# A change to a kernel

A Trainium2 kernel in raw Bass. Each change is traced through the code before it is run; then its result is given, and at the end why.

## The inputs

From the reference program:

~~~python
kernel_name = 'mk_prb_d1_jaxref_r8_8adad0'
~~~

The reference program's inputs, by name, type and shape:

~~~text
L0_attn_x: float32 [2, 1024, 256]
L0_attn_Wq_sem: float32 [256, 512]
L0_attn_Wk_sem: float32 [256, 128]
L0_attn_Wq_geo: float32 [256, 512]
L0_attn_Wk_geo: float32 [256, 128]
L0_attn_Wv: float32 [256, 256]
L0_attn_Wo: float32 [1024, 256]
L0_attn_logit_scale: float32 [16]
L0_ffn_router_w: float32 [16, 256]
L0_ffn_expert_bias: float32 [16]
L0_ffn_gate_proj: float32 [16, 256, 224]
L0_ffn_up_proj: float32 [16, 256, 224]
L0_ffn_down_proj: float32 [16, 224, 256]
~~~

## The kernel

This version passes the check below. Parts that the changes do not touch are left out, as marked.

~~~python
from contextlib import ExitStack
import concourse.bass as bass
from concourse import mybir
F32 = mybir.dt.float32
F32R = mybir.dt.float32r
BF16 = mybir.dt.bfloat16
I32 = mybir.dt.int32
U32 = mybir.dt.uint32
ALU = mybir.AluOpType
ACT = mybir.ActivationFunctionType
AX = mybir.AxisListType
P = 128
NB, T, D = 2, 1024, 256
N = NB * T
TB = T // P
NT = N // P
DC = D // P
H, HKV, DS, DV = 16, 4, 32, 64
RH = DS // 2
G = H // HKV
KD = HKV * DS
MB, LW = 64, 128
NBLK = (T - LW) // MB
NKEY = NBLK + LW
HK = H * NBLK
HALF = HK // 2
E, K, I = 16, 4, 224
IH = I // 2
NS = N * K // P + E - 1
NROW = N * K
EPS = 1e-5
NEG = -1e9
SCALE = 1.0 / float(DS) ** 0.5
DMA = 16
WGU, WDN = DC * 2 * I, 2 * D
WHL = WGU + WDN
REMOTE = TB - 1
EARLY = E - 2 * (REMOTE - 1)
GROUPS, GT = 4, 4
UNITS = NB * HKV
CHUNK = NT * K // UNITS
def columns(*parts):
    at, out = 0, {}
    for name, n in parts:
        out[name] = (at, n)
        at += n
    return out, at
CK, NCK = columns(("ident", P), ("cos", TB * RH), ("sin", TB * DS), ("hide", TB * NBLK), ("any", TB), ("more", TB), ("even", TB))
CA, NCA = columns(("below", P), ("pool", 2), ("iota_e", E), ("iota_j", NS), ("iota_p", P), ("column", NT * K), ("row", 1), ("trash", NS),
                  ("pad_row", 1), ("carry", E * NT))
CC, NCC = columns(("heads", H), ("pair", 2), ("quad", G), ("hide_l", NKEY), ("copies", HKV * P))
def build(nc, x, wq_sem, wk_sem, wq_geo, wk_geo, wv, wo, logit_scale, router_w, expert_bias, gate, up, down,
# ... lines 53 to 55 left out
    xn_d = nc.dram_tensor("xn_rows", (N + P, D), F32, kind="Internal").ap()
    part_d = nc.dram_tensor("attended_rows", (N, D), F32, kind="Internal").ap()
    y_d = nc.dram_tensor("expert_rows", (NROW + NS * P, D), F32, kind="Internal").ap()
    ds = bass.ds
    ctx = ExitStack()
    with ctx:
        base = (nc.sbuf_base + 63) // 64 * 64
        class Region:
            def __init__(self, start, size):
                self.start, self.at, self.end = start, start, start + size
            def take(self, name, shape, dtype=F32):
                size = 2 if dtype == BF16 else 4
                for n in shape[1:]:
                    size *= n
                size = (size + 31) // 32 * 32
                assert self.at + size <= self.end, (name, self.at + size - self.end)
                t = nc.alloc_sbuf_tensor_at(name, list(shape), dtype, offset=self.at)
                self.at += size
                return t
        class Spans:
            def __init__(self, *regions):
                self.regions = regions
            def room(self, size):
                return next(r for r in self.regions if r.at + size <= r.end)
            def take(self, name, shape, dtype=F32):
                size = 4
                for n in shape[1:]:
                    size *= n
                return self.room((size + 31) // 32 * 32).take(name, shape, dtype)
            def block(self, size):
                r = self.room(size)
                r.at += size
                return r.at - size
        KEEP, ATT = 3808, 16384
        LOOP = 229368 // 32 * 32 - base - E * 2 * WHL * 4 - KEEP - ATT
        ctx.enter_context(nc.sbuf_tensor("arena", [P, (229368 - base) // 128 * 32], F32))
# ... lines 92 to 142 left out
        S_SIZE = 26112
# ... lines 144 to 220 left out
        bank = [ctx.enter_context(nc.psum_tensor(f"bank{n}", [P, 512], F32)) for n in range(8)]
        def const(t, table, name):
            at, n = table[name]
            return t[:, at:at + n]
# ... lines 225 to 227 left out
        def sem(name):
            return ctx.enter_context(nc.semaphore(name))
        def several(name, n=2):
            return [sem(f"{name}{p}") for p in range(n)]
# ... lines 232 to 243 left out
        wqT_ready, wrep_ready = sem("wqT_ready"), sem("wrep_ready")
        diagonals_ready = sem("diagonals_ready")
        set_done, set_kept = sem("set_done"), sem("set_kept")
        l_q, l_qs, l_qsT, l_rope, l_qt, l_qT = (sem("l_" + n) for n in ("q_done", "qs_done", "qsT_ready", "roped", "q_turned", "qT_ready"))
        l_read = sem("l_s_read")
        l_s, l_max, l_ex, l_p, l_t, l_pT, l_pv, l_osb = (
            sem("l_" + n) for n in ("s_done", "max_ready", "exp_ready", "p_ready", "turned", "pT_ready", "pv_done", "o_ready"))
        l_ot, l_oT, l_pt, l_prT, l_o = (sem("l_" + n) for n in ("o_turned", "oT_ready", "p_turned", "prT_ready", "all_done"))
        lx_in = sem("lx_in")
        xc_in, xr_in = several("xc_in"), several("xr_in")
        c_xt, c_xT, c_q, c_rope, c_qt, c_qT, c_s, c_d, c_ex, c_p, c_pt, c_pT, c_o, c_out, c_stored, c_rot, c_masked, c_max = (
            several("c_" + n) for n in ("x_turned", "xT_ready", "q_done", "roped", "q_turned", "qT_ready", "s_done", "d_ready", "exp_ready",
                                        "p_ready", "p_turned", "pT_ready", "o_done", "out_ready", "out_stored", "rotated", "masked", "max_ready"))
        c_sum, c_all, c_rec = sem("c_sum_ready"), sem("c_all_ready"), sem("c_rec_ready")
        gathered, scattered = several("gathered", 4), several("scattered", 4)
        in_idx, out_idx, x_turned, xh_ready, xl_ready, gu_done, sg_ready = (
            sem(n) for n in ("in_idx", "out_idx", "x_turned", "xh_ready", "xl_ready", "gu_done", "sg_ready"))
        av_ready, av_turned, ah_ready, al_ready, y_done, y_ready = (
            sem(n) for n in ("av_ready", "av_turned", "ah_ready", "al_ready", "y_done", "y_ready"))
        part_in, yv_in, total_ready, t_link, out_stored = sem("part_in"), several("yv_in", 4), several("total_ready", 4), several("t_link"), sem("out_stored")
        block = ctx.enter_context(nc.Block())
        L_BANKS = (1, 2, 3, 5)
        def rows(dram, t, n=1):
            return dram[ds(t * P, n * P), :]
        def of_expert(w, e):
            width = WGU if w in (wgu, wgu_h, wgu_l) else WDN
            return w[:, ds(e * width, width)]
        def load_expert(eng, e, arrived):
            gate_v = gate.rearrange("e (c p) n -> p e c n", p=P)
            up_v = up.rearrange("e (c p) n -> p e c n", p=P)
            down_v = down.rearrange("e (c p) n -> p e c n", p=IH)
            gu = of_expert(wgu, e).rearrange("p (c n) -> p c n", c=DC)
            dn = of_expert(wdn, e).rearrange("p (c n) -> p c n", c=2)
            eng.dma_start(gu[:, :, 0:I], gate_v[:, ds(e, 1), :, :].rearrange("p o c n -> p (o c) n")).then_inc(arrived, DMA)
            eng.dma_start(gu[:, :, I:2 * I], up_v[:, ds(e, 1), :, :].rearrange("p o c n -> p (o c) n")).then_inc(arrived, DMA)
            eng.dma_start(dn, down_v[:, ds(e, 1), :, :].rearrange("p o c n -> p (o c) n")).then_inc(arrived, DMA)
        class Pair:
            def __init__(self, i, off=0, counts=None):
                self.i, self.off, self.counts = i, off, counts
            @property
            def number(self):
                return self.i + self.off
            @property
            def par(self):
                return self.off % 2
            @property
            def first(self):
                return self.counts is None and self.off == 0
            def more(self, k):
                return Pair(self.i, self.off + k, self.counts)
            @property
            def exists(self):
                return self.counts is not None or 0 <= self.off < REMOTE
            def count(self, k):
                return self.counts[self.off + k] if self.counts else self.off + k
        def pairs(eng, body, lo, hi):
            body(Pair(0, 0))
            with eng.Fori(0, (REMOTE - 3) // 2) as r:
                counts = {v: eng.to_reg(2 * r + v) for v in range(1 + lo, 3 + hi)}
                for off in (1, 2):
                    body(Pair(2 * r, off, counts))
            for off in range(REMOTE - 2, REMOTE):
                body(Pair(0, off))
        ROUND = 8
        class Tile:
            def __init__(self, i, r, counts=None):
                self.i, self.r, self.counts = i, r, counts
            def __add__(self, d):
                return Tile(self.i, self.r + d, self.counts)
            @property
            def exists(self):
                return self.r >= 0 and (self.counts is not None or self.r < NS)
            @property
            def number(self):
                return self.i * ROUND + self.r
            @property
            def place(self):
                return self.r % 4
            @property
            def par(self):
                return self.r % 2
            @property
            def done(self):
                return self.counts[0][self.r + 1] if self.counts else self.r + 1
            def first_there(self):
                return self.counts is None and self.r < 4
            def dmas(self, more=0):
                lap = self.r // 4 + more
                return self.counts[1][lap] if self.counts else lap * DMA
        def steps(eng, step, rounds, tiles, laps):
            for r in range(-2, ROUND + 1):
                step(Tile(0, r))
            with eng.Fori(1, rounds) as i:
                counts = ({v: eng.to_reg(ROUND * i + v) for v in range(tiles[0], tiles[1] + ROUND)},
                          {v: eng.to_reg((ROUND // 4 * i + v) * DMA) for v in laps})
                for r in range(1, ROUND + 1):
                    step(Tile(i, r, counts))
            for r in range(ROUND * rounds + 1, NS + 1):
                step(Tile(0, r))
        @block.sync
        def _(sp):
            x_v = x.rearrange("b (t p) d -> p b t d", p=P)
            for q in range(GROUPS):
                for b in range(NB):
                    sp.dma_start(x_all[:, 2 * q:2 * q + 2, b, :], x_v[:, b, 2 * q:2 * q + 2, :]).then_inc(x_in[q], DMA)
            by_chunk = lambda w: w.rearrange("(c p) n -> p c n", p=P)
            sp.dma_start(rw[:, :], router_w).then_inc(const_in, DMA)
            sp.dma_start(ck[:, :], const_k).then_inc(const_in, DMA)
            sp.dma_start(wkr[:, :, 0:KD], by_chunk(wk_geo)).then_inc(const_in, DMA)
            sp.dma_start(ca[:, :], const_a).then_inc(const_in, DMA)
            sp.dma_start(wks[:, :, :], by_chunk(wk_sem)).then_inc(kv_in, DMA)
            sp.dma_start(wv_s[:, :, :], by_chunk(wv)).then_inc(kv_in, DMA)
            sp.dma_start(lscale[:, :], logit_scale.rearrange("(a h) -> a h", a=1).to_broadcast([P, H])).then_inc(kv_in, DMA)
            sp.dma_start(cc[:, :], const_c).then_inc(kv_in, DMA)
            sp.dma_start(ebias[:, :], expert_bias.rearrange("(a e) -> a e", a=1).to_broadcast([P, E])).then_inc(kv_in, DMA)
            sp.dma_start(wqs[:, :, :], by_chunk(wq_sem)).then_inc(q_in, DMA)
            sp.dma_start(wqg[:, :, :], by_chunk(wq_geo)).then_inc(q_in, DMA)
            sp.dma_start(wo_s[:, :, :], wo.rearrange("(c p) n -> p c n", p=P)).then_inc(q_in, DMA)
            sp.wait_ge(zeros_ready, 1)
            sp.dma_start(xn_d[N:N + P, :], zero[:, :]).then_inc(zero_stored, DMA)
            for q in range(GROUPS):
                sp.wait_ge(xn_ready, GT * (q + 1))
                sp.dma_start(xn_d[q * GT * P:(q + 1) * GT * P, :].rearrange("(s p) d -> p s d", p=P), xnb[q % 2][:, :, :]).then_inc(xn_stored[q % 2], DMA)
            for u in range(NB):
                sp.dma_start(xr[u][:, :], rows(x_rows, u * TB + REMOTE)).then_inc(lx_in, DMA)
            with sp.Fori(0, EARLY) as e:
                load_expert(sp, e, w_early)
            for u in range(NB):
                sp.wait_ge(c_out[u], 1)
                sp.dma_start(part_d[(2 * REMOTE + u) * P:(2 * REMOTE + u + 1) * P, :], xr[u][:, :]).then_inc(c_stored[u], DMA)
            def load_normalised(i, n=None):
                for u in range(NB):
                    if n is not None:
                        sp.wait_ge(c_xt[u], n)
                    sp.dma_start(xc[u][:, :], rows(xn_d, 2 * i + u)).then_inc(xc_in[u], DMA)
            def load_residual(i):
                for u in range(NB):
                    sp.wait_ge(c_stored[u], (i + 1) * DMA)
                    sp.dma_start(xr[u][:, :], rows(x_rows, u * TB + i)).then_inc(xr_in[u], DMA)
            def store_sum(i):
                for u in range(NB):
                    sp.wait_ge(c_out[u], i + 2)
                    sp.dma_start(rows(part_d, 2 * i + u), xr[u][:, :]).then_inc(c_stored[u], DMA)
            def load_pair(i):
                for s in range(2):
                    load_expert(sp, EARLY + 2 * i + s, w_late)
# ... lines 390 to 417 left out
            def load_choices(i, s):
                sp.dma_start(yv[s][:, :, :], y_v[:, ds((4 * i + s) * K, K), :]).then_inc(yv_in[s], DMA)
# ... lines 420 to 427 left out
        def _(gp):
            nc.gpsimd.memset(zero[:, :], 0.0).then_inc(zeros_ready, 1)
            nc.gpsimd.memset(vb[:, :, :, :], 0.0).then_inc(zeros_ready, 1)
            def split_low(e):
                gp.wait_ge(w_hi, e + 1)
                nc.gpsimd.tensor_tensor(of_expert(wgu_l, e), of_expert(wgu, e), of_expert(wgu_h, e).bitcast(F32), ALU.subtract)
                nc.gpsimd.tensor_tensor(of_expert(wdn_l, e), of_expert(wdn, e), of_expert(wdn_h, e).bitcast(F32), ALU.subtract).then_inc(w_lo, 1)
# ... lines 435 to 438 left out
            AHEAD = 6
            def gather(s, row_numbers, turned):
                gp.wait_ge(zero_stored, DMA)
                gp.wait_ge(in_idx, row_numbers)
                if turned is not None:
                    gp.wait_ge(x_turned, turned)
                gp.indirect_dma_start(xg[s][:, :], None, xn_d, bass.IndirectOffsetOnAxis(idx_in[s][:, 0:1], 0)).then_inc(gathered[s], DMA)
            def scatter(s, n):
                gp.wait_ge(lists_ready, 1)
                gp.wait_ge(out_idx, n)
                gp.wait_ge(y_ready, n)
                gp.indirect_dma_start(y_d, bass.IndirectOffsetOnAxis(idx_out[s][:, 0:1], 0), ysb[s][:, :], None).then_inc(scattered[s], DMA)
            for t in range(AHEAD):
                gather(t % 4, t + 1, t - 3 if t >= 4 else None)
            LAPS = (NS - AHEAD) // 4
            with gp.Fori(0, LAPS) as i:
                count = [gp.to_reg(4 * i + v) for v in range(1, AHEAD + 5)]
                for r in range(4):
                    gather((r + AHEAD) % 4, count[r + AHEAD], count[r + AHEAD - 4])
# ... lines 458 to 463 left out
        def _(act):
# ... lines 465 to 496 left out
            for n in range(2 * HKV):
                g = n % HKV
                act.wait_ge(rep_done, n + 1)
                nc.scalar.activation((rep_s if n < HKV else rep_g)[:, g, :, :], bank[(5, 6, 2, 3)[n % 4]][:, 0:NB * NKEY].rearrange("p (b k) -> p b k", b=NB),
                                     ACT.Copy, scale=hscale[:, g:g + 1]).then_inc(rep_kept, 1)
            for b in range(NB):
# ... lines 503 to 511 left out
            def split_high(e):
                nc.scalar.copy(of_expert(wgu_h, e), of_expert(wgu, e))
                nc.scalar.copy(of_expert(wdn_h, e), of_expert(wdn, e)).then_inc(w_hi, 1)
# ... lines 515 to 520 left out
            def l_exp(n):
                q = n % 2
                act.wait_ge(l_max, n + 1)
                if n >= 2:
                    act.wait_ge(l_t, n - 1)
                    act.wait_ge(l_p, n - 1)
                for h in range(G):
                    last = nc.scalar.activation(lex[q][:, h, :], l2[q][:, h, :], ACT.Exp, bias=lneg[q][:, h:h + 1], accum_out=lsum[q][:, h:h + 1])
                last.then_inc(l_ex, 1)
            def l_keep(n):
                act.wait_ge(l_t, n + 1)
                if n >= 2:
                    act.wait_ge(l_pv, n - 1)
                nc.scalar.copy(lpT[n % 2][:, :, :], bank[6][:, :].rearrange("p (h n) -> p h n", h=G)).then_inc(l_pT, 1)
# ... lines 535 to 543 left out
                act.wait_ge(l_ot, u + 1)
                for m in range(2):
                    last = nc.scalar.copy(oT[u][:, 4 * m:4 * m + 4, :], bank[((1, 2), (3, 5))[u][m]][:, :].rearrange("p (h n) -> p h n", h=4))
                last.then_inc(l_oT, 1)
                act.wait_ge(l_pt, u + 1)
                nc.scalar.copy(prT[u][0:HALF, 0, :], bank[(6, 4)[u]][0:HALF, 0:P])
                nc.scalar.copy(prT[u][:, 1, :], bank[(6, 4)[u]][0:HALF + 1, P:D]).then_inc(l_prT, 1)
            def x_keep(u, t):
                act.wait_ge(c_xt[u], t.count(1))
                nc.scalar.copy(xcT[u][t.par][:, :, :], bank[u][:, 0:D].rearrange("p (c n) -> p c n", c=DC)).then_inc(c_xT[u], 1)
            def p_keep(u, t):
                act.wait_ge(c_pt[u], t.count(1))
                nc.scalar.copy(prT[u][0:HALF, 0, :], bank[u][0:HALF, D:D + P])
                nc.scalar.copy(prT[u][:, 1, :], bank[u][0:HALF + 1, D + P:2 * D]).then_inc(c_pT[u], 1)
            def attention_act(t):
                for u in range(NB):
                    act.wait_ge(c_qt[u], t.count(1))
                    nc.scalar.copy(qrT[u][:, :, :], bank[4 + u][:, :].rearrange("p (g n) -> p g n", g=HKV)).then_inc(c_qT[u], 1)
                pair_left = t.counts is not None or t.off < REMOTE - 1
                if pair_left:
                    act.wait_ge(w_late, (t.number + 1) * 6 * DMA)
                    split_high(EARLY + 2 * t.number)
                if not t.first:
                    for u in range(NB):
                        p_keep(u, t.more(-1))
                for u in range(NB):
                    act.wait_ge(c_d[u], t.count(1))
                    nc.scalar.activation(pr[u][:, 0:HK], pr[u][:, 0:HK], ACT.Exp).then_inc(c_ex[u], 1)
                    if u == 0 and pair_left:
                        split_high(EARLY + 1 + 2 * t.number)
                if t.more(2).exists:
                    for u in range(NB):
                        x_keep(u, t.more(2))
            for n in range(2):
                for u in range(NB):
                    x_keep(u, Pair(0, n))
            pairs(act, attention_act, 0, 3)
            for u in range(NB):
                p_keep(u, Pair(0, REMOTE - 1))
            def step(j):
                t = j + 2
                if t.exists:
                    act.wait_ge(x_turned, t.done)
                    nc.scalar.copy(xh[t.par][:, :, :], bank[t.par][:, 0:D].rearrange("p (c n) -> p c n", c=DC)).then_inc(xh_ready, 1)
                t = j + 1
                if t.exists:
                    act.wait_ge(gu_done, t.done)
                    nc.scalar.activation(sg[t.par][:, :], bank[2 + t.par][:, 0:I], ACT.Silu).then_inc(sg_ready, 1)
                t = j
                if t.exists:
                    act.wait_ge(av_turned, t.done)
                    nc.scalar.copy(ah[t.par][:, :, :], bank[4 + t.par][0:IH, 0:2 * P].rearrange("p (c n) -> p c n", c=2)).then_inc(ah_ready, 1)
                if j.counts is None and j.r == 0:
                    for u in range(NB):
                        act.wait_ge(c_stored[u], TB * DMA)
                t = j + -1
                if t.exists:
                    act.wait_ge(y_done, t.done)
                    if not t.first_there():
                        act.wait_ge(scattered[t.place], t.dmas())
                    nc.scalar.copy(ysb[t.place][:, :], bank[6 + t.par][:, 0:D]).then_inc(y_ready, 1)
            steps(act, step, (NS - 3) // ROUND, (1, 4), (0, 1))
            with act.Fori(0, NT // 4) as i:
                for s in range(4):
                    act.wait_ge(total_ready[s], i + 1)
                    act.dma_start(rows(out_rows, (s % 2) * TB + 2 * i + s // 2), total[:, :, :].rearrange("p t d -> p (t d)")[:, ds((4 * i + s) * D, D)]).then_inc(out_stored, DMA)
        @block.vector
        def _(dve):
            count = [0]
            def link(ins):
                count[0] += 1
                ins.then_inc(dve_step, 1)
                dve.wait_ge(dve_step, count[0])
            for q in range(GROUPS):
                dve.wait_ge(x_in[q], NB * DMA)
                for t in range(2 * q, 2 * q + 2):
                    for b in range(NB):
                        last = nc.vector.bn_stats(stats[:, NB * t + b, :], x_all[:, t, b, :])
            link(last)
            dve.wait_ge(rw_t, 1)
            nc.vector.tensor_copy(wkr[:, :, KD:KD + E], bank[6][:, 0:DC * E].rearrange("p (c n) -> p c n", c=DC)).then_inc(rwT_ready, 1)
            link(nc.vector.tensor_tensor(dif[:, :], stats[:, :, 1], stats[:, :, 4], ALU.subtract))
            nc.vector.tensor_tensor(mean[:, :], stats[:, :, 1], stats[:, :, 4], ALU.add)
            nc.vector.tensor_tensor(var[:, :], stats[:, :, 2], stats[:, :, 5], ALU.add)
            link(nc.vector.tensor_tensor(tmp[:, :], dif[:, :], dif[:, :], ALU.mult))
            link(nc.vector.tensor_scalar(var[:, :], var[:, :], 1.0 / D, EPS, ALU.mult, ALU.add))
            nc.vector.scalar_tensor_tensor(var[:, :], tmp[:, :], 0.25, var[:, :], ALU.mult, ALU.add).then_inc(var_ready, 1)
            link(nc.vector.tensor_scalar(mean[:, :], mean[:, :], 0.5, None, ALU.mult))
            dve.wait_ge(var_ready, 1)
            dve.wait_ge(std_ready, 1)
            link(nc.vector.reciprocal(rstd[:, :], tmp[:, :]))
            link(nc.vector.tensor_tensor(dif[:, :], rstd[:, :], rstd[:, :], ALU.mult))
            link(nc.vector.tensor_tensor(dif[:, :], dif[:, :], var[:, :], ALU.mult))
            link(nc.vector.tensor_scalar(dif[:, :], dif[:, :], -0.5, 1.5, ALU.mult, ALU.add))
            link(nc.vector.tensor_tensor(rstd[:, :], rstd[:, :], dif[:, :], ALU.mult))
            def normalise(q):
                h = q % 2
                if q >= 2:
                    dve.wait_ge(xn_turned, 2 * q - 2)
                    dve.wait_ge(xn_stored[h], DMA)
                for s in range(GT):
                    z = q * GT + s
                    nc.vector.tensor_scalar(xnb[h][:, s, :], x_all[:, z // NB, z % NB, :], mean[:, z:z + 1], rstd[:, z:z + 1],
                                            ALU.subtract, ALU.mult).then_inc(xn_ready, 1)
            def over_heads(v, n):
                return v.rearrange("p (o d) -> p o d", o=1).to_broadcast([P, n, RH])
# ... lines 650 to 729 left out
            for b in range(NB):
                for g in range(HKV):
                    n = 2 * g if g >= 2 else 8 + 2 * g
                    last = nc.vector.tensor_copy(vb[:, b, n:n + 2, HALF:HALF + 1], vsum[:, b, g:g + 1].rearrange("p (o n) -> p o n", o=1).to_broadcast([P, 2, 1]))
            last.then_inc(diagonals_ready, 1)
# ... lines 735 to 762 left out
            def rope_q(raw_bank, u, t):
                raw = raw_bank[:, :].rearrange("p (g h d) -> p g h d", g=H, h=2)
                t2 = q2[:, :].rearrange("p (g h d) -> p g h d", g=H, h=2)
                co = cos[:, ds(t * RH, RH)].rearrange("p (o d) -> p o d", o=1).to_broadcast([P, 2 * H, RH])
                nc.vector.tensor_tensor(q1[u][:, :].rearrange("p (g d) -> p g d", d=RH), raw_bank[:, :].rearrange("p (g d) -> p g d", d=RH), co, ALU.mult)
                for half in range(2):
                    sn = sin[:, ds(t * DS + half * RH, RH)].rearrange("p (o d) -> p o d", o=1).to_broadcast([P, H, RH])
                    last = nc.vector.tensor_tensor(t2[:, :, half, :], raw[:, :, 1 - half, :], sn, ALU.mult)
                return last
            def rope_sum(u, done):
                nc.vector.tensor_tensor(q1[u][:, :], q1[u][:, :], q2[:, :], ALU.add).then_inc(done, 1)
            def over_keys(v, n=H, k=NBLK):
                return v.rearrange("p (h o) -> p h o", o=1).to_broadcast([P, n, k])
# ... lines 776 to 782 left out
            def l_scores(n):
                q = n % 2
                dve.wait_ge(l_s, n + 1)
                if n >= 2:
                    dve.wait_ge(l_ex, n - 1)
                for h in range(G):
                    last = nc.vector.tensor_tensor(l2[q][:, h, :], bank[L_BANKS[h]][:, 0:NKEY], hide_l, ALU.add)
                last.then_inc(l_read, 1)
                dve.wait_ge(l_read, n + 1)
                link(nc.vector.tensor_reduce(lmax[q][:, :], l2[q][:, :, :], axis=AX.X, op=ALU.max))
                nc.vector.tensor_scalar(lneg[q][:, :], lmax[q][:, :], -1.0, None, ALU.mult).then_inc(l_max, 1)
            def l_probabilities(n):
                q, u, g = n % 2, n // HKV, n % HKV
                dve.wait_ge(l_ex, n + 1)
                link(nc.vector.reciprocal(lrec[n % 4][:, :], lsum[q][:, :]))
                nc.vector.tensor_tensor(pr[u][:, g * G * NBLK:(g + 1) * G * NBLK].rearrange("p (h k) -> p h k", h=G),
                                        lex[q][:, :, 0:NBLK], over_keys(lrec[n % 4][:, :], G, NBLK), ALU.mult).then_inc(l_p, 1)
            def l_values(n):
                q, u, g = n % 2, n // HKV, n % HKV
                dve.wait_ge(l_pv, n + 1)
                nc.vector.tensor_tensor(osb[u][:, g * G * DV:(g + 1) * G * DV].rearrange("p (h d) -> p h d", h=G),
                                        bank[(7, 4)[q]][:, 0:D].rearrange("p (h d) -> p h d", h=G),
                                        over_keys(lrec[n % 4][:, :], G, DV), ALU.mult).then_inc(l_osb, 1)
            def onehot_rows(n):
                if n >= 2:
                    dve.wait_ge(pair_used, n - 1)
                cols = slice(n * CHUNK, (n + 1) * CHUNK)
                j = onehot_j[n % 2]
                def each(v, width, o="p (c o) -> p c o"):
                    return v.rearrange(o, o=1).to_broadcast([P, CHUNK, width])
                link(nc.vector.tensor_tensor(j[:, :, 0, :], each(iota_j, NS, "p (o r) -> p o r"), each(jf[:, cols], NS), ALU.is_equal))
                nc.vector.tensor_tensor(onehot_p[n % 2][:, :, :], each(iota_p, P, "p (o r) -> p o r"), each(rf[:, cols], P), ALU.is_equal)
                link(nc.vector.tensor_scalar(j[:, :, 1, :], j[:, :, 0, :], const(ca, CA, "row"), None, ALU.mult))
                nc.vector.tensor_tensor(j[:, :, 0, :], j[:, :, 0, :], each(column[:, cols], NS), ALU.mult).then_inc(pair_ready, 1)
# ... lines 817 to 846 left out
            def heads_of(v):
                return v[:, 0:HK].rearrange("p (h k) -> p h k", h=H)
            def rope(u, t):
                dve.wait_ge(c_q[u], t.count(1))
                if not t.first:
                    dve.wait_ge(c_qt[u], t.count(0))
                if u or not t.first:
                    dve.wait_ge(c_rope[1 - u], t.count(u))
                rope_q(bank[2 + u], u, t.number).then_inc(c_rot[u], 1)
                dve.wait_ge(c_rot[u], t.count(1))
                rope_sum(u, c_rope[u])
            def shifted(u, t):
                dve.wait_ge(c_s[u], t.count(1))
                if not t.first:
                    dve.wait_ge(c_pt[u], t.count(0))
                nc.vector.scalar_tensor_tensor(
                    heads_of(pr[u]), bank[6 + u][:, 0:HK].rearrange("p (h k) -> p h k", h=H), any_key[:, ds(t.number, 1)],
                    hide[:, ds(t.number * NBLK, NBLK)].rearrange("p (o k) -> p o k", o=1).to_broadcast([P, H, NBLK]), ALU.mult, ALU.add).then_inc(c_masked[u], 1)
                dve.wait_ge(c_masked[u], t.count(1))
                nc.vector.tensor_reduce(smax[u][:, :], heads_of(pr[u]), axis=AX.X, op=ALU.max).then_inc(c_max[u], 1)
                nc.vector.tensor_copy(pr[u][:, HK:HK + 1], even[:, ds(t.number, 1)])
                dve.wait_ge(c_max[u], t.count(1))
                nc.vector.tensor_tensor(heads_of(pr[u]), heads_of(pr[u]), over_keys(smax[u][:, :]), ALU.subtract).then_inc(c_d[u], 1)
            def row_sum(u, t):
                dve.wait_ge(c_ex[u], t.count(1))
                nc.vector.tensor_reduce(ssum[:, u, :], heads_of(pr[u]), axis=AX.X, op=ALU.add).then_inc(c_sum, 1)
            def probabilities(t):
                dve.wait_ge(c_sum, 2 * t.number + 2)
                if t.first:
                    nc.vector.tensor_scalar(ssum[:, :, :], ssum[:, :, :], more[:, 0:1], None, ALU.add).then_inc(c_all, 1)
                    dve.wait_ge(c_all, 1)
                nc.vector.reciprocal(srec[:, :, :], ssum[:, :, :]).then_inc(c_rec, 1)
                dve.wait_ge(c_rec, t.count(1))
                for u in range(NB):
                    nc.vector.tensor_tensor(heads_of(pr[u]), heads_of(pr[u]), over_keys(srec[:, u, :]), ALU.mult).then_inc(c_p[u], 1)
            def attended(u, t):
                dve.wait_ge(c_o[u], t.count(1))
                dve.wait_ge(xr_in[u], (t.number + 1) * DMA)
                nc.vector.tensor_tensor(xr[u][:, :], bank[4 + u][:, 0:D], xr[u][:, :], ALU.add).then_inc(c_out[u], 1)
            def attention(t):
                for u in range(NB):
                    if t.more(1).exists:
                        rope(u, t.more(1))
                    shifted(u, t)
                row_sum(0, t)
                if not t.first:
                    for u in range(NB):
                        attended(u, t.more(-1))
                row_sum(1, t)
                probabilities(t)
            for u in range(NB):
                rope(u, Pair(0, 0))
            pairs(dve, attention, 0, 2)
            for u in range(NB):
                attended(u, Pair(0, REMOTE - 1))
            def rows_in(t):
                if not t.first_there():
                    dve.wait_ge(gathered[t.place], t.dmas())
                nc.vector.tensor_scalar(idx_in[t.place][:, :], tok_i[:, ds(t.number, 1)], 0.0, None, ALU.add).then_inc(in_idx, 1)
            def step(j):
                t = j + 2
                if t.exists:
                    dve.wait_ge(xh_ready, t.done)
                    nc.vector.tensor_tensor(xl[t.par][:, :, :], bank[t.par][:, 0:D].rearrange("p (c n) -> p c n", c=DC),
                                            xh[t.par][:, :, :].bitcast(F32), ALU.subtract).then_inc(xl_ready, 1)
                t = j + 6
                if t.exists:
                    rows_in(t)
                t = j + 1
                if t.exists:
                    dve.wait_ge(sg_ready, t.done)
                    nc.vector.tensor_tensor(av[t.par][:, :], bank[2 + t.par][:, I:2 * I], sg[t.par][:, :], ALU.mult).then_inc(av_ready, 1)
                t = j
                if t.exists:
                    dve.wait_ge(ah_ready, t.done)
                    nc.vector.tensor_tensor(al[t.par][:, :, :], bank[4 + t.par][0:IH, 0:2 * P].rearrange("p (c n) -> p c n", c=2),
                                            ah[t.par][:, :, :].bitcast(F32), ALU.subtract).then_inc(al_ready, 1)
                t = j + -1
                if t.exists:
                    if not t.first_there():
                        dve.wait_ge(scattered[t.place], t.dmas())
                    nc.vector.tensor_scalar(idx_out[t.place][:, :], dest_i[:, ds(t.number, 1)], 0.0, None, ALU.add).then_inc(out_idx, 1)
            for r in range(4):
                rows_in(Tile(0, r))
            steps(dve, step, (NS - 7) // ROUND, (2, 5), (0, 1, 2, 3))
            w_all = weight[:, :, :].rearrange("p t k -> p (t k)")
            dve.wait_ge(part_in, DMA)
            with dve.Fori(0, NT // 4) as i:
                for s0 in (0, 2):
                    for k in range(K):
                        for s in (s0, s0 + 1):
                            z = 4 * i + s
                            if k == 0:
                                dve.wait_ge(yv_in[s], (i + 1) * DMA)
                            else:
                                dve.wait_ge(t_link[s % 2], (2 * i + s // 2) * (K - 1) + k)
                            o = total[:, :, :].rearrange("p t d -> p (t d)")[:, ds(z * D, D)]
                            acc = part[:, :, :].rearrange("p t d -> p (t d)")[:, ds(z * D, D)] if k == 0 else o
                            ins = nc.vector.scalar_tensor_tensor(o, yv[s][:, k, :], w_all[:, ds(z * K + k, 1)], acc, ALU.mult, ALU.add)
                            ins.then_inc(t_link[s % 2] if k < K - 1 else total_ready[s], 1)
        @block.tensor
        def _(pe):
            def mm(o, lhsT, rhs, start, stop):
                return nc.tensor.matmul(o, lhsT, rhs, start=start, stop=stop)
            pe.wait_ge(const_in, 4 * DMA)
            for c in range(DC):
                last = nc.tensor.transpose(bank[6][:, c * E:(c + 1) * E], rw[:, c * P:(c + 1) * P], ident[0:E, 0:E])
            last.then_inc(rw_t, 1)
            pe.wait_ge(rwT_ready, 1)
            def turn(t):
                if t >= 3:
                    pe.wait_ge(xT_ready, t - 2)
                for b in range(NB):
                    pe.wait_ge(xn_ready, NB * t + b + 1)
                    for c in range(DC):
                        at = b * D + c * P
                        last = nc.tensor.transpose(bank[t % 3][:, at:at + P], xnb[t // 2 % 2][:, t % 2 * NB + b, c * P:(c + 1) * P], ident)
                last.then_inc(xn_turned, 1)
            def project(t):
                pe.wait_ge(xT_ready, t + 1)
                if t >= 4:
                    pe.wait_ge(rope_done, t - 3)
                for b in range(NB):
                    for c in range(DC):
                        last = mm(bank[3 + t % 4][:, b * (KD + E):(b + 1) * (KD + E)], xT[t // 2 % 2][:, t % 2 * NB + b, c, :], wkr[:, c, :], c == 0, c == DC - 1)
                last.then_inc(k_raw, 1)
            def block_means(t):
                pe.wait_ge(rope_done, t + 1)
                for b in range(NB):
                    at = b * 2 * TB + 2 * t
                    last = mm(bank[7][:, at:at + 2], rope1[t // 2 % 2][:, t % 2, b, :], pool2, True, True)
                last.then_inc(pooled, 1)
            turn(0)
# ... lines 980 to 1002 left out
            for n in range(2 * HKV):
# ... lines 1004 to 1009 left out
                if n < HKV:
                    for c in range(DC):
                        last = mm(o, wk_rep[:, c, g, :, :].rearrange("p h d -> p (h d)"), x_keys[:, c, :, :].rearrange("p b k -> p (b k)"), c == 0, c == DC - 1)
                else:
                    last = mm(o, copies[:, g * P:(g + 1) * P], kgeo_t[:, :, :].rearrange("p b k -> p (b k)"), True, True)
                last.then_inc(rep_done, 1)
            for g in range(HKV):
# ... lines 1017 to 1023 left out
            sel_v = sel[:, :, :].rearrange("p t e -> p (t e)")
            mm(bank[4][:, NT * E:2 * NT * E], below, sel_v, True, True)
            mm(bank[0][:, 0:NT * E], ones[:, :], sel_v, True, True).then_inc(ranked, 1)
            pe.wait_ge(diagonals_ready, 1)
            pe.wait_ge(rep_kept, 2 * HKV)
            for b in range(NB):
                for c in range(DC):
                    for g in range(HKV):
                        at = c * HK + g * G * NBLK
                        last = mm(bank[5 + b][:, at:at + G * NBLK], wqT[:, g, c * P:(c + 1) * P],
                                  bd_s[:, b, g, :, :].rearrange("p h k -> p (h k)"), True, True)
                last.then_inc(set_done, 1)
            pe.wait_ge(diagonals_ready, 3)
# ... lines 1037 to 1058 left out
            def turn_queries(o, u):
                for g in range(HKV):
                    last = nc.tensor.transpose(o[:, g * P:(g + 1) * P], q1[u][:, g * P:(g + 1) * P], ident)
                return last
# ... lines 1063 to 1065 left out
            def l_score(n):
                u, g = n // HKV, n % HKV
                if n == 0:
                    pe.wait_ge(l_qT, NB)
                    pe.wait_ge(l_qsT, NB)
                else:
                    pe.wait_ge(l_read, n)
                for h in range(G):
                    o = bank[L_BANKS[h]][:, 0:NKEY]
                    own = slice(h * DS, (h + 1) * DS)
                    mm(o, qrT[u][own, g, :], rep_g[own, g, u, :], True, False)
                    last = mm(o, qsT[u][own, g, :], rep_s[own, g, u, :], False, True)
                last.then_inc(l_s, 1)
            def invert(n):
                pe.wait_ge(pair_ready, n + 1)
                for m in range(CHUNK):
                    last = mm(bank[0][:, 0:2 * NS], onehot_p[n % 2][:, m, :], onehot_j[n % 2][:, m, :, :].rearrange("p d j -> p (d j)"), n == 0 and m == 0, n == UNITS - 1 and m == CHUNK - 1)
                last.then_inc(pair_used if n < UNITS - 1 else inverse_done, 1)
            def l_turn(n):
                pe.wait_ge(l_ex, n + 1)
                if n >= 1:
                    pe.wait_ge(l_pT, n)
                for h in range(G):
                    last = nc.tensor.transpose(bank[6][:, h * P:(h + 1) * P], lex[n % 2][:, h, NBLK:NKEY], ident)
                last.then_inc(l_t, 1)
            def l_value(n):
                u, g = n // HKV, n % HKV
                pe.wait_ge(l_pT, n + 1)
                if n >= 2:
                    pe.wait_ge(l_osb, n - 1)
                for h in range(G):
                    last = mm(bank[(7, 4)[n % 2]][:, h * DV:(h + 1) * DV], lpT[n % 2][:, h, :], vloc[:, u, g * DV:(g + 1) * DV], True, True)
                last.then_inc(l_pv, 1)
            l_score(0)
# ... lines 1100 to 1117 left out
            for u in range(NB):
                o = bank[(7, 1)[u]][:, 0:D]
                pe.wait_ge(l_oT, u + 1)
                for n in range(8):
                    mm(o, oT[u][:, n, :], wo_s[:, n, :], n == 0, False)
                pe.wait_ge(l_prT, u + 1)
                mm(o, prT[u][0:HALF, 0, :], vw[0:HALF, u, 0, :], False, False)
                mm(o, prT[u][:, 1, :], vw[:, u, 1, :], False, True).then_inc(l_o, 1)
            def x_turn(u, t):
                pe.wait_ge(xc_in[u], (t.number + 1) * DMA)
                for c in range(DC):
                    last = nc.tensor.transpose(bank[u][:, c * P:(c + 1) * P], xc[u][:, c * P:(c + 1) * P], ident)
                last.then_inc(c_xt[u], 1)
            def q_project(u, t):
                pe.wait_ge(c_xT[u], t.count(1))
                for c in range(DC):
                    last = mm(bank[2 + u][:, :], xcT[u][t.par][:, c, :], wqg[:, c, :], c == 0, c == DC - 1)
                last.then_inc(c_q[u], 1)
            def q_turn(u, t):
                pe.wait_ge(c_rope[u], t.count(1))
                if not t.first:
                    pe.wait_ge(c_out[u], t.count(0))
                turn_queries(bank[4 + u], u).then_inc(c_qt[u], 1)
            def score(u, t):
                pe.wait_ge(c_qT[u], t.count(1))
                if not t.first:
                    pe.wait_ge(c_d[u], t.count(0))
                for c in range(DC):
                    mm(bank[6 + u][:, 0:HK], xcT[u][t.par][:, c, :], asem[:, u, c, :], c == 0, False)
                for g in range(HKV):
                    last = mm(bank[6 + u][:, g * G * NBLK:(g + 1) * G * NBLK], qrT[u][:, g, :], bd_g[:, u, g, :, :].rearrange("p h k -> p (h k)"),
                              False, g == HKV - 1)
                last.then_inc(c_s[u], 1)
            def p_turn(u, t):
                pe.wait_ge(c_p[u], t.count(1))
                if t.more(2).exists:
                    pe.wait_ge(c_xT[u], t.count(3))
                nc.tensor.transpose(bank[u][0:HALF, D:D + P], pr[u][:, 0:HALF], ident)
                nc.tensor.transpose(bank[u][0:HALF + 1, D + P:2 * D], pr[u][:, HALF:HK + 1], ident).then_inc(c_pt[u], 1)
            def attend(u, t):
                pe.wait_ge(c_pT[u], t.count(1))
                o = bank[4 + u][:, 0:D]
                mm(o, prT[u][0:HALF, 0, :], vw[0:HALF, u, 0, :], True, False)
                mm(o, prT[u][:, 1, :], vw[:, u, 1, :], False, True).then_inc(c_o[u], 1)
            def attention_pe(t):
                for u in range(NB):
                    q_turn(u, t)
                for u in range(NB):
                    if t.more(1).exists:
                        q_project(u, t.more(1))
                    score(u, t)
                    if u == 0 and not t.first:
                        for v in range(NB):
                            p_turn(v, t.more(-1))
                if not t.first:
                    for u in range(NB):
                        attend(u, t.more(-1))
                if t.more(2).exists:
                    for u in range(NB):
                        x_turn(u, t.more(2))
            pe.wait_ge(lists_ready, 1)
            pe.wait_ge(l_prT, NB)
            for u in range(NB):
                pe.wait_ge(c_out[u], 1)
            for u in range(NB):
                x_turn(u, Pair(0, 0))
            for u in range(NB):
                q_project(u, Pair(0, 0))
            for u in range(NB):
                x_turn(u, Pair(0, 1))
            pairs(pe, attention_pe, 0, 3)
            for u in range(NB):
                p_turn(u, Pair(0, REMOTE - 1))
            for u in range(NB):
                attend(u, Pair(0, REMOTE - 1))
            pe.wait_ge(w_lo, E)
            for u in range(NB):
                pe.wait_ge(c_out[u], TB)
            def three(o, hi, lo, w_hi_, w_lo_, e, width):
                for c in range(2):
                    cols = ds((e * 2 + c) * width, width)
                    mm(o, hi[:, c, :], w_hi_[:, cols], c == 0, False)
                    mm(o, hi[:, c, :], w_lo_[:, cols], False, False)
                    last = mm(o, lo[:, c, :], w_hi_[:, cols], False, c == 1)
                return last
            known = {}
            def expert(t):
                if t.counts is None or t.r < 2 or t.r not in known:
                    e = pe.value_load(te_i[0:1, ds(t.number, 1)], min_val=0, max_val=E - 1)
                    if t.counts is None:
                        return e
                    known[t.r] = e
                return known[t.r]
            def step(j):
                t = j + 2
                if t.exists:
                    pe.wait_ge(gathered[t.place], t.dmas(1))
                    for c in range(DC):
                        last = nc.tensor.transpose(bank[t.par][:, c * P:(c + 1) * P], xg[t.place][:, c * P:(c + 1) * P], ident)
                    last.then_inc(x_turned, 1)
                t = j + 1
                if t.exists:
                    e = expert(t)
                    pe.wait_ge(xl_ready, t.done)
                    three(bank[2 + t.par][:, 0:2 * I], xh[t.par], xl[t.par], wgu_h, wgu_l, e, 2 * I).then_inc(gu_done, 1)
                t = j
                if t.exists:
                    pe.wait_ge(av_ready, t.done)
                    for c in range(2):
                        last = nc.tensor.transpose(bank[4 + t.par][0:IH, c * P:(c + 1) * P], av[t.par][:, c * IH:(c + 1) * IH], ident)
                    last.then_inc(av_turned, 1)
                t = j + -1
                if t.exists:
                    e = expert(t)
                    pe.wait_ge(al_ready, t.done)
                    three(bank[6 + t.par][:, 0:D], ah[t.par], al[t.par], wdn_h, wdn_l, e, D).then_inc(y_done, 1)
            steps(pe, step, (NS - 3) // ROUND, (1, 4), (1, 2, 3))
def constants():
    import numpy as np
    f = np.float32
    p = np.arange(P)
    k, a, c = (np.zeros((P, n), f) for n in (NCK, NCA, NCC))
    def put(m, table, name, v):
        at, n = table[name]
        m[:, at:at + n] = np.asarray(v, f).reshape(P, n)
    inv = (1.0 / np.power(f(10000.0), np.arange(0, DS, 2, dtype=f) / f(DS))).astype(f)
    ang = (np.arange(T, dtype=f)[:, None] * inv).astype(f)
    cos, sin = np.cos(ang).astype(f), np.sin(ang).astype(f)
    tiles = lambda v: v.reshape(TB, P, -1).transpose(1, 0, 2)
    pos = np.arange(TB)[:, None] * P + p[None, :]
    see = (np.arange(NBLK) * MB + MB - 1)[None, None, :] <= pos[:, :, None]
    none = pos.T < MB - 1
    put(k, CK, "ident", np.eye(P))
    put(k, CK, "cos", tiles(cos))
    put(k, CK, "sin", tiles(np.concatenate([-sin, sin], 1)))
    put(k, CK, "hide", np.where(see, 0.0, NEG).transpose(1, 0, 2))
    put(k, CK, "any", ~none)
    put(k, CK, "more", none * LW)
    put(k, CK, "even", none / f(NKEY))
    put(a, CA, "below", p[:, None] < p[None, :])
    put(a, CA, "pool", np.stack([p < MB, p >= MB], 1) / f(MB))
    put(a, CA, "iota_e", np.tile(np.arange(E), (P, 1)))
    put(a, CA, "iota_j", np.tile(np.arange(NS), (P, 1)))
    put(a, CA, "iota_p", np.tile(p, (P, 1)))
    put(a, CA, "column", np.tile(np.arange(NT * K), (P, 1)))
    put(a, CA, "row", p + 1)
    put(a, CA, "trash", NROW + 1 + np.arange(NS)[None, :] * P + p[:, None])
    put(a, CA, "pad_row", N * K + p)
    put(a, CA, "carry", np.tile(np.arange(NT) > 0, (P, E)))
    put(c, CC, "heads", (p[:, None] // DS == np.arange(H)[None, :] % G) * f(SCALE))
    put(c, CC, "pair", p[:, None] // DV == np.arange(2)[None, :])
    put(c, CC, "quad", p[:, None] // DS == np.arange(G)[None, :])
    put(c, CC, "hide_l", np.concatenate([np.zeros((P, NBLK)), np.where(p[None, :] <= p[:, None], 0.0, NEG)], 1))
    put(c, CC, "copies", np.stack([p[:, None] == g * DS + p[None, :] % DS for g in range(HKV)], 1))
    return k, a, c
INPUTS = ["L0_attn_x", "L0_attn_Wq_sem", "L0_attn_Wk_sem", "L0_attn_Wq_geo", "L0_attn_Wk_geo", "L0_attn_Wv", "L0_attn_Wo",
          "L0_attn_logit_scale", "L0_ffn_router_w", "L0_ffn_expert_bias", "L0_ffn_gate_proj", "L0_ffn_up_proj", "L0_ffn_down_proj"]
def kernel(**inputs):
    import numpy as np
    import concourse.bacc as bacc
    from concourse.bass_utils import run_bass_kernel_spmd
    nc = bacc.Bacc("TRN2", target_bir_lowering=False, num_devices=1, dynamic_dma_scratch_size=8192)
    arrays = {name: np.ascontiguousarray(inputs[name]) for name in INPUTS}
    arrays["const_k"], arrays["const_a"], arrays["const_c"] = constants()
    handles = [nc.dram_tensor(f"in_{name}", a.shape, mybir.dt.from_np(a.dtype), kind="ExternalInput").ap() for name, a in arrays.items()]
    out = nc.dram_tensor("out_rows", (NB, T, D), F32, kind="ExternalOutput").ap()
    build(nc, *handles, out)
    r = run_bass_kernel_spmd(nc, [{f"in_{name}": a for name, a in arrays.items()}], core_ids=[0])
    return r.results[0]["out_rows"]
~~~

## The check

Each version is built for the chip and then run in the instruction-level simulator with its race detector on. The run must end, and the outputs must be finite and agree with the reference within bounds. A version can fail by a data race, a semaphore race, a deadlock, NaN or inf, wrong values, a read of memory that it has not written, or a refusal by the build. The simulator fills memory that was never written with NaN and refuses most reads of bytes that still belong to an earlier tile.

## Change 1, to the kernel above

~~~diff
--- before.py
+++ after.py
@@ -277,6 +277,13 @@
             eng.dma_start(gu[:, :, 0:I], gate_v[:, ds(e, 1), :, :].rearrange("p o c n -> p (o c) n")).then_inc(arrived, DMA)
             eng.dma_start(gu[:, :, I:2 * I], up_v[:, ds(e, 1), :, :].rearrange("p o c n -> p (o c) n")).then_inc(arrived, DMA)
             eng.dma_start(dn, down_v[:, ds(e, 1), :, :].rearrange("p o c n -> p (o c) n")).then_inc(arrived, DMA)
+        class Counts(dict):
+            def __init__(self, eng, a, i, dma=False):
+                super().__init__()
+                self.eng, self.a, self.i, self.dma = eng, a, i, dma
+            def __missing__(self, v):
+                self[v] = self.eng.to_reg((self.a * self.i + v) * DMA if self.dma else self.a * self.i + v)
+                return self[v]
         class Pair:
             def __init__(self, i, off=0, counts=None):
                 self.i, self.off, self.counts = i, off, counts
@@ -296,10 +303,10 @@
                 return self.counts is not None or 0 <= self.off < REMOTE
             def count(self, k):
                 return self.counts[self.off + k] if self.counts else self.off + k
-        def pairs(eng, body, lo, hi):
+        def pairs(eng, body):
             body(Pair(0, 0))
             with eng.Fori(0, (REMOTE - 3) // 2) as r:
-                counts = {v: eng.to_reg(2 * r + v) for v in range(1 + lo, 3 + hi)}
+                counts = Counts(eng, 2, r)
                 for off in (1, 2):
                     body(Pair(2 * r, off, counts))
             for off in range(REMOTE - 2, REMOTE):
@@ -330,12 +337,11 @@
             def dmas(self, more=0):
                 lap = self.r // 4 + more
                 return self.counts[1][lap] if self.counts else lap * DMA
-        def steps(eng, step, rounds, tiles, laps):
+        def steps(eng, step, rounds):
             for r in range(-2, ROUND + 1):
                 step(Tile(0, r))
             with eng.Fori(1, rounds) as i:
-                counts = ({v: eng.to_reg(ROUND * i + v) for v in range(tiles[0], tiles[1] + ROUND)},
-                          {v: eng.to_reg((ROUND // 4 * i + v) * DMA) for v in laps})
+                counts = Counts(eng, ROUND, i), Counts(eng, ROUND // 4, i, True)
                 for r in range(1, ROUND + 1):
                     step(Tile(i, r, counts))
             for r in range(ROUND * rounds + 1, NS + 1):
@@ -577,7 +583,7 @@
             for n in range(2):
                 for u in range(NB):
                     x_keep(u, Pair(0, n))
-            pairs(act, attention_act, 0, 3)
+            pairs(act, attention_act)
             for u in range(NB):
                 p_keep(u, Pair(0, REMOTE - 1))
             def step(j):
@@ -602,7 +608,7 @@
                     if not t.first_there():
                         act.wait_ge(scattered[t.place], t.dmas())
                     nc.scalar.copy(ysb[t.place][:, :], bank[6 + t.par][:, 0:D]).then_inc(y_ready, 1)
-            steps(act, step, (NS - 3) // ROUND, (1, 4), (0, 1))
+            steps(act, step, (NS - 3) // ROUND)
             with act.Fori(0, NT // 4) as i:
                 for s in range(4):
                     act.wait_ge(total_ready[s], i + 1)
@@ -896,7 +902,7 @@
                 probabilities(t)
             for u in range(NB):
                 rope(u, Pair(0, 0))
-            pairs(dve, attention, 0, 2)
+            pairs(dve, attention)
             for u in range(NB):
                 attended(u, Pair(0, REMOTE - 1))
             def rows_in(t):
@@ -928,7 +934,7 @@
                     nc.vector.tensor_scalar(idx_out[t.place][:, :], dest_i[:, ds(t.number, 1)], 0.0, None, ALU.add).then_inc(out_idx, 1)
             for r in range(4):
                 rows_in(Tile(0, r))
-            steps(dve, step, (NS - 7) // ROUND, (2, 5), (0, 1, 2, 3))
+            steps(dve, step, (NS - 7) // ROUND)
             w_all = weight[:, :, :].rearrange("p t k -> p (t k)")
             dve.wait_ge(part_in, DMA)
             with dve.Fori(0, NT // 4) as i:
@@ -1185,7 +1191,7 @@
                 q_project(u, Pair(0, 0))
             for u in range(NB):
                 x_turn(u, Pair(0, 1))
-            pairs(pe, attention_pe, 0, 3)
+            pairs(pe, attention_pe)
             for u in range(NB):
                 p_turn(u, Pair(0, REMOTE - 1))
             for u in range(NB):
@@ -1231,7 +1237,7 @@
                     e = expert(t)
                     pe.wait_ge(al_ready, t.done)
                     three(bank[6 + t.par][:, 0:D], ah[t.par], al[t.par], wdn_h, wdn_l, e, D).then_inc(y_done, 1)
-            steps(pe, step, (NS - 3) // ROUND, (1, 4), (1, 2, 3))
+            steps(pe, step, (NS - 3) // ROUND)
 def constants():
     import numpy as np
     f = np.float32
~~~

### Trace

1. The diff, hunk by hunk.
 - New class `Counts(dict)`: starts empty, and `__missing__` builds `eng.to_reg(...)` on the first subscript of a key.
 - `pairs`: drops `lo, hi`. `counts` becomes `Counts(eng, 2, r)` in place of a dict filled beforehand.
 - `steps`: drops `tiles, laps`. `counts` becomes a tuple of two `Counts`, with multipliers 8 and 2, the second with `dma=True`.
 - Call sites on scalar, vector and tensor: the range arguments go away.
 - No buffer, bank, semaphore name or shape changes. Only the wait values inside the two kinds of `Fori` body can change.

2. Call sites. `pairs(eng, body)` is called for act, dve and pe; `steps(eng, step, rounds)` for the same three, with rounds (NS - 3)//8, (NS - 7)//8, (NS - 3)//8 as before. NS = 2048*4//128 + 15 = 79, so rounds are 9, 9 and 9. The printed calls match the new signatures.

3. `steps`, arithmetic. The old first table was `ROUND * i + v`; the new one is `self.a * self.i + v` with a = 8. The old second table was `(ROUND // 4 * i + v) * DMA`; the new one is `(2*i + v) * DMA`, since the conditional expression applies `* DMA` to the bracket only. At i = 1, `done` for r = 1 subscripts key 2 and gives 10; tile 9 is 0-based, so its completion count is 10. For lap 1 at i = 1 the value is (2+1)*16 = 48. The values agree.

4. `steps`, the selector. `done` reads `self.counts[0][self.r + 1] if self.counts else self.r + 1`. Here `self.counts` is a tuple of two elements, which is truthy whatever the dicts hold. The subscript happens, `__missing__` stores the register, and later uses find it. `dmas` has the same test on the same tuple. Every key reached was in the old range, so the set of registers is no larger. The registers are now computed at first use in the straight-line body, on the same engine, before the wait that uses them. This half holds.

5. `pairs`, arithmetic. The old value was `2 * r + v`; the new is `2*i + v` with i = r. Were it reached, it would be the same number.

6. `pairs`, the selector. `Pair.count` reads `return self.counts[self.off + k] if self.counts else self.off + k`. Question: what is the truth value of `self.counts` here? It is the `Counts` object itself, not a tuple. It defines no `__bool__`, so a dict's truth is its length. `super().__init__()` leaves it with length 0. The first `count` call therefore takes the `else` branch and returns the plain integer `self.off + k`. Nothing is subscripted, so `__missing__` does not run and the dict stays empty for the next call too.
 Does any other line fill it? `first`, `exists` and `pair_left` use `is None` / `is not None`, and `more` only passes the object on. No printed line subscripts a Pair's counts elsewhere. So every `t.count(k)` in the loop body is a constant, while the earlier table was a filled, truthy dict.

7. How many trips? REMOTE = TB - 1 = 7, and `eng.Fori(0, (REMOTE - 3) // 2)` is `Fori(0, 2)`: r = 0 and r = 1. On r = 0, `off + k` equals 2*0 + off + k, so pairs 1 and 2 get the right numbers. On r = 1 the pairs are 3 and 4, whose `number` is 2 + off, but `count(1)` gives 2 and 3 in place of 4 and 5. All these waits are two too low. The epilogue uses `Pair(0, 5)` and `Pair(0, 6)` with `counts` None and is right.

8. Vector queue, r = 1, off = 1, `rope(u, t.more(1))` for pair 4. `rope_q(...)` writes `q1[u]` and `q2`, incrementing `c_rot[u]` to 5. Then `dve.wait_ge(c_rot[u], t.count(1))` waits for 3 instead of 5, already met by earlier pairs. `rope_sum` reads `q1[u]` and `q2` at once. Does the vector queue order this by itself? The Trainium skill states that the drain between Vector instructions does not make a same-engine read-after-write safe without a semaphore. So this read is unordered with the writes just before it, on every schedule.

9. `shifted` for pair 3: `c_masked[u]` is waited at 2 rather than 4, so `tensor_reduce` reads `pr[u]` with no order after the `scalar_tensor_tensor` that writes it. `c_max[u]` and `c_rec` go the same way: the subtract may read `smax` before it is written, and the multiply may read an old `srec`. The `c_sum` wait uses `2 * t.number + 2` and remains right, as do `xr_in`, `xc_in` and `w_late`, which use `number`.

10. Across engines. On pair 3 the tensor queue waits `c_rope[u]` at 2 before `turn_queries(bank[4 + u], u)`; pair 3 needs 4. It may turn `q1[u]` while vector still writes it. `pe.wait_ge(c_out[u], t.count(0))` at 1 rather than 3 lets PE overwrite `bank[4 + u]` while `attended` for an earlier pair still reads it. The Trainium skill says such overlap of two engines in one bank and quadrant is a collision error, not a stall. On scalar, `c_qt`, `c_d` and `c_xt` are equally stale.

11. Could it hang instead? Each stale threshold is lower than the right one, and increments are unchanged, so every wait is met no later than before. Could it be a semaphore race? The counters keep one incrementing place each and are not cleared; the constants simply pass early. The unordered bytes are what is exposed. The left-out lines do not fill a Pair's `Counts`, as far as the printed code shows, and l_score has no part in this.

12. Forecast. The build should accept integer waits. The `steps` half is sound because a tuple is truthy; the `pairs` half never uses its registers. The certain fault, met on trip r = 1, is the vector read-after-write on `q1`, `q2` and `pr`, joined by cross-engine overlaps on `q1` and banks 4 and 5. Wrong values could follow, but the detector should report a data race first.

Verdict before the run: it fails with a data race (chance of passing: 3 in 100).

### Result

The version failed with a data race.

~~~text
RaceCondition: Single-core race (core 0)
READ(q1_0_78) without proper synchronization with prior op WRITE(q1_0_78) which is DVE instruction #397, but this READ is only synchronized with DVE instructions through #393.
Prior Instruction I-2159 : DVE TensorTensor wait:S[c_rotated0]>=4 out=[dt.float32@q1_0_78_set:[[512, 128], [1, 512]]] in=[dt.float32@q1_0_78_set:[[512, 128], [1, 512]], dt.float32@q2_80_set:[[512, 128], [1, 512]]] op=AluOpType.add  update:S[c_roped0]++1
Current Instruction I-3448 :  PE Matmult wait:S[c_out_ready0]>=1 out=[dt.float32@bank4_set:[[512, 128], [1, 128]]] in=[dt.float32@const_k_55_set:[[648, 128], [1, 128]], dt.float32@q1_0_78_set:[[512, 128], [1, 128]]] start_tensor_calc=True stop_tensor_calc=True is_transpose=True tile_size=(128, 128) tile_position=(0, 0) 
~~~

## Trying a fix

Steps 6 and 10 found this. The message's PE transpose waits `c_out_ready0` >= 1, `t.count(0)` at off 1, and reads pair 3's `q1_0_78`; its DVE add, #397, waited `c_rotated0` >= 4. The `Pair.count` selector must test for absence, not emptiness.

~~~diff
--- before.py
+++ after.py
@@ -303,5 +303,5 @@
                 return self.counts is not None or 0 <= self.off < REMOTE
             def count(self, k):
-                return self.counts[self.off + k] if self.counts else self.off + k
+                return self.counts[self.off + k] if self.counts is not None else self.off + k
         def pairs(eng, body):
             body(Pair(0, 0))
~~~

With `is not None`, an empty `Counts` is subscripted, so `__missing__` supplies `2 * r + v` and trip r = 1 waits for pairs 3 and 4 properly. The printed loop calls reach keys 1 to 5 at most on scalar and tensor and 1 to 4 on vector, within the old ranges. `Tile` tests a nonempty tuple and needs no change. The remaining risk is registers now being made between instructions, where allocation or a left-out line could object; that is small. Chance of passing: 94 in 100.

The patched version passed the check.

The run confirms the one-line patch, though not on a chip. It cures the fault: the loop body gets `2 * r + v` again, and the lazily filled `Counts` stays, with no extra order. Nothing is given up. `Tile.done` and `Tile.dmas` still test truth, which is harmless because their `counts` is either `None` or a non-empty tuple.

## Why change 1 failed

By Python's rule, a dict without `__bool__` is false at length 0, and `__missing__` runs only on a subscript. A truth test that guards every subscript therefore keeps such a dict empty. Before the change the table was filled eagerly, hence truthy, and the same selector was safe. A chip could be harmed too: the Trainium skill (architecture overview) calls unsynchronised access by two engines to the same memory a real hazard.

The trace in hindsight. Step 6 decided it, with step 7's recount of the r = 1 trip. Step 10 named the reported kind of pair: `c_rope[u]` at 2 where "pair 3 needs 4". Steps 8 and 12 put the vector read-after-write in front; the message reports the tensor read against a vector write instead.

Step 11 is false in "the counters keep one incrementing place each": `attended` raises `c_out[u]` only 7 times, yet `pe.wait_ge(c_out[u], TB)` needs 8 and a wait for 1 precedes the pairs, so another place, not printed, raises it.

The failure on a stale wait bears out step 6's reading that no left-out line fills the dict. The other exposed accesses, on `q2`, `pr` and bank 4 or 5, share the stale counts, and the patched version has the right ones there. None of them was run as a separate failure.

To carry over. When an eagerly filled dict becomes one filled on first use, check every truth test of it: an empty dict is false, so `if self.counts` can choose the other branch and prevent the filling. Then recount the waits on the second loop trip, since the first can agree by chance.
